# A change to a kernel

A Trainium2 kernel in Tile for eight cores. Each change is traced through the code before it is run; then its result is given, and at the end why.

## The inputs

From the reference program:

~~~python
kernel_name = 'mk_macaron_d1_jaxref_r8_68ff08'
_drawn_inputs = setup_float32
def setup_float32(seed: int=0):
    np.random.seed(seed)
    _w = jnp.asarray
    def _L0_attn_setup():
        import jax, jax.numpy as jnp
        import numpy as np
        D_MODEL = 128
        N_HEADS = 16
        D_K = D_MODEL // N_HEADS
        THETA = 10000.0
        def _rope(x, pos):
            half = D_K // 2
            inv_freq = THETA ** (-jnp.arange(0, half, dtype=jnp.float32) * 2.0 / D_K)
            ang = pos[:, None].astype(jnp.float32) * inv_freq[None, :]
            cos, sin = (jnp.cos(ang), jnp.sin(ang))
            x1, x2 = (x[..., 0::2], x[..., 1::2])
            r1 = x1 * cos - x2 * sin
            r2 = x1 * sin + x2 * cos
            out = jnp.stack([r1, r2], axis=-1).reshape(x.shape)
            return out
        key = jax.random.key(0)
        ks = jax.random.split(key, 5)
        b, s = (4, 256)
        sc = 1.0 / np.sqrt(D_MODEL)
        return {'x': jax.random.normal(ks[0], (b, s, D_MODEL), dtype=jnp.float32), 'Wq': jax.random.normal(ks[1], (D_MODEL, D_MODEL), dtype=jnp.float32) * sc, 'Wk': jax.random.normal(ks[2], (D_MODEL, D_MODEL), dtype=jnp.float32) * sc, 'Wv': jax.random.normal(ks[3], (D_MODEL, D_MODEL), dtype=jnp.float32) * sc, 'Wo': jax.random.normal(ks[4], (D_MODEL, D_MODEL), dtype=jnp.float32) * sc}
    _L0_attn_in = _L0_attn_setup()
    def _L0_ffn_setup():
        import jax, jax.numpy as jnp
        import numpy as np
        B, S, D, F, E = (4, 256, 128, 512, 8)
        LN_EPS = 1e-05
        key = jax.random.key(0)
        ks = jax.random.split(key, 6)
        sc = 0.02
        return {'x': jax.random.normal(ks[0], (B, S, D), dtype=jnp.float32), 'Wr': jax.random.normal(ks[1], (D, E), dtype=jnp.float32) * sc, 'br': jnp.zeros((E,), jnp.float32), 'ln_g': jnp.ones((D,), jnp.float32), 'ln_b': jnp.zeros((D,), jnp.float32), 'W1': jax.random.normal(ks[2], (E, D, F), dtype=jnp.float32) * sc, 'b1': jnp.zeros((E, F), jnp.float32), 'W2': jax.random.normal(ks[3], (E, F, D), dtype=jnp.float32) * sc, 'b2': jnp.zeros((E, D), jnp.float32)}
    _L0_ffn_in = _L0_ffn_setup()
    _d = {'L0_attn_x': _L0_attn_in['x'], 'L0_attn_Wq': _L0_attn_in['Wq'], 'L0_attn_Wk': _L0_attn_in['Wk'], 'L0_attn_Wv': _L0_attn_in['Wv'], 'L0_attn_Wo': _L0_attn_in['Wo'], 'L0_ffn_Wr': _L0_ffn_in['Wr'], 'L0_ffn_br': _L0_ffn_in['br'], 'L0_ffn_ln_g': _L0_ffn_in['ln_g'], 'L0_ffn_ln_b': _L0_ffn_in['ln_b'], 'L0_ffn_W1': _L0_ffn_in['W1'], 'L0_ffn_b1': _L0_ffn_in['b1'], 'L0_ffn_W2': _L0_ffn_in['W2'], 'L0_ffn_b2': _L0_ffn_in['b2']}
    _x0 = _d['L0_attn_x']
    _d['L0_attn_x'] = jax.random.normal(jax.random.fold_in(jax.random.key(0), 1), (4, 1024, 128), dtype=_x0.dtype)
    del _x0
    return _d
def setup_float32(seed=0):
    import zlib
    import numpy as np
    out = dict(_drawn_inputs(seed))
    spreads = {'L0_ffn_br': (0.0, 0.381),
     'L0_ffn_ln_g': (1.0, 0.6),
     'L0_ffn_ln_b': (0.0, 0.8),
     'L0_ffn_b1': (0.0, 0.8),
     'L0_ffn_b2': (0.0, 0.452)}
    factors = {'L0_ffn_Wr': 2.753, 'L0_ffn_W1': 4.869, 'L0_ffn_W2': 3.81}
    for name, (base, spread) in spreads.items():
        noise = np.random.default_rng([zlib.crc32(name.encode()), seed]).standard_normal(out[name].shape)
        drawn = base * np.exp(spread * noise) if base else spread * noise
        out[name] = jnp.asarray(drawn.astype(out[name].dtype))
    for name, factor in factors.items():
        out[name] = (out[name] * factor).astype(out[name].dtype)
    return out
def setup_inputs():
    return {k: jnp.asarray(v).astype(jnp.bfloat16) for k, v in setup_float32(0).items()}
~~~

## The kernel

This version passes the check below.

~~~python
import numpy as np
import ml_dtypes
import concourse.bass as bass
import concourse.tile as tile
from concourse import mybir
from concourse.replica_groups import get_cc_xor_peer_info
BF = mybir.dt.bfloat16
F32 = mybir.dt.float32
I32 = mybir.dt.int32
A = mybir.AluOpType
F = mybir.ActivationFunctionType
X = mybir.AxisListType.X
ET = mybir.EngineType
POOL = ET.Pool
EPS = 1e-5
E = 8
NEG = -1.0e30
SCALE = 1.0 / float(np.sqrt(8.0))
SAFE = 75.0
def input_shard_spec():
    return {"L0_attn_x": (("core_a", "core_b"), None, None)}
def _tables():
    ident = np.eye(128, dtype=np.float32)
    p = np.arange(128)
    desc = np.tile(8.0 - np.arange(8, dtype=np.float32)[None, :], (128, 1))
    hblk = (p[:, None] // 8 == np.arange(16)[None, :]).astype(np.float32)
    cf = np.concatenate([ident, ident - 1.0 / 128.0, desc, hblk], axis=1)
    m16 = np.repeat(hblk[:, :, None], 64, axis=2).reshape(128, 1024)
    cb = np.concatenate([ident, m16, hblk @ hblk.T], axis=1).astype(ml_dtypes.bfloat16)
    sel = np.zeros((8, 8, 128), np.float32)
    for e in range(8):
        sel[e, e, :] = 1.0
    sel = sel.reshape(8, 1024).astype(ml_dtypes.bfloat16)
    inv = 10000.0 ** (-np.arange(4, dtype=np.float64) * 2.0 / 8.0)
    core = np.zeros((2, 128, 1088), np.float32)
    freq = inv[(p % 8) // 2]
    kk = np.arange(64)
    for c in range(2):
        pos = (np.arange(8)[:, None] * 128 + c + 2 * np.arange(64)[None, :]).reshape(-1)
        ang = freq[:, None] * pos[None, :]
        core[c, :, 0:512] = np.cos(ang)
        core[c, :, 512:1024] = np.sin(ang)
        core[c, 0:64, 1024:1088] = np.where(kk[:, None] <= kk[None, :], 0.0, NEG)
        core[c, 64:128, 1024:1088] = np.where(kk[:, None] < kk[None, :] + c, 0.0, NEG)
    return cf, cb, sel, core.astype(ml_dtypes.bfloat16)
def _peer(arm, r_to):
    me = arm.logical
    tgt = me - me % 8 + r_to
    return get_cc_xor_peer_info(me, me ^ tgt, node_id_4=arm.node_id_4)
INF = float("inf")
def _merge(streams, fill, spawned):
    t = 0.0
    live = []
    recent = []
    for g in streams:
        live.append([g, next(g)])
    while live:
        best, bready = None, INF
        for ent in live:
            r = ent[1][0]
            r = r() if callable(r) else r
            if r <= t:
                best = ent
                break
            if r < bready:
                bready, best = r, ent
        else:
            assert bready < INF, "all streams blocked"
            gap = bready - t
            if gap > 0.25:
                recent = [q for q in recent if q[0] > t - 3.0 + gap]
                n = fill(gap, 3400 - sum(q[1] for q in recent))
                recent.append((t, n))
            t = bready
        item = best[1]
        start = t
        recent.append((t, item[2] if len(item) > 2 else item[1] * 1900))
        t = t + item[1]
        try:
            best[1] = best[0].send(start)
        except StopIteration:
            live.remove(best)
        while spawned:
            g = spawned.pop()
            live.insert(0, [g, next(g)])
    return t
def kernel(tc, ins, outs):
    nc = tc.nc
    out = outs[0]
    x_in = ins["L0_attn_x"]
    cf_np, cb_np, sel_np, core_np = _tables()
    cf_d = nc.inline_tensor(cf_np, name="cf_tab")
    cb_d = nc.inline_tensor(cb_np, name="cb_tab")
    sel_d = nc.inline_tensor(sel_np, name="sel_tab")
    core_d = nc.inline_tensor(core_np, name="core_tab")
    PS = bass.MemoryType.PSUM
    with (
        tc.tile_pool(name="const", bufs=1) as cp,
        tc.tile_pool(name="work", bufs=2) as wp,
        tc.tile_pool(name="pp", bufs=12) as ppool,
        tc.tile_pool(name="psS", bufs=2, space=PS) as psS,
        tc.tile_pool(name="psO", bufs=1, space=PS) as psO,
        tc.tile_pool(name="psM", bufs=3, space=PS) as psM,
    ):
        pid = nc.sync.partition_id()
        cpar = nc.sync.snap(pid % 2)
        xv = x_in[0, :, :].rearrange("(t p c) d -> c p t d", t=4, c=2)
        xall = cp.tile([128, 4, 128], BF, name="xall")
        warm = cp.tile([128, 1], F32, name="warm")
        nc.vector.memset(warm[:], 0.0)
        nc.sync.dma_start(out=xall[:], in_=xv[bass.ds(cpar, 1)].rearrange("o p t d -> (o p) t d"))
        cb = cp.tile([128, 1280], BF, name="cb")
        nc.scalar.dma_start(out=cb[:, 0:128], in_=cb_d[:, 0:128])
        wr_b = cp.tile([128, 8], BF, name="wr_b")
        nc.scalar.dma_start(out=wr_b[:], in_=ins["L0_ffn_Wr"][:, :])
        cf = cp.tile([128, 280], F32, name="cf")
        nc.scalar.dma_start(out=cf[:], in_=cf_d[:, :])
        warm2 = cp.tile([128, 1], F32, name="warm2")
        nc.scalar.activation(warm2[:], warm[:], F.Exp)
        sel = cp.tile([128, 1024], BF, name="sel")
        nc.gpsimd.memset(sel[:], 0.0)
        gb_b = cp.tile([128, 2], BF, name="gb_b")
        nc.gpsimd.dma_start(out=gb_b[:, 0:1], in_=ins["L0_ffn_ln_g"][:].rearrange("(p o) -> p o", o=1))
        nc.gpsimd.dma_start(out=gb_b[:, 1:2], in_=ins["L0_ffn_ln_b"][:].rearrange("(p o) -> p o", o=1))
        br_b = cp.tile([128, 8], BF, name="br_b")
        nc.gpsimd.dma_start(out=br_b[:], in_=ins["L0_ffn_br"][:].partition_broadcast(128))
        nc.gpsimd.dma_start(out=sel[0:8, :], in_=sel_d[:, :])
        b1r = cp.tile([128, 512], BF, name="b1r")
        nc.gpsimd.memset(b1r[:], 0.0)
        b2r = cp.tile([8, 128], BF, name="b2r")
        dum = cp.tile([128, 512], BF, name="dum")
        nc.vector.memset(dum[:], 0.0)
        nc.gpsimd.dma_start(out=b1r[0:8, :], in_=ins["L0_ffn_b1"][:, :])
        nc.gpsimd.dma_start(out=b2r[:], in_=ins["L0_ffn_b2"][:, :])
        wqkvo = cp.tile([128, 4, 128], BF, name="wqkvo")
        for i, nm in enumerate(("Wq", "Wk", "Wv", "Wo")):
            nc.sync.dma_start(out=wqkvo[:, i, :], in_=ins["L0_attn_" + nm][:, :])
        w1 = []
        for q in range(4):
            a = cp.tile([128, 2, 512], BF, name=f"w1_{q}")
            nc.sync.dma_start(out=a[:], in_=ins["L0_ffn_W1"][2 * q : 2 * q + 2, :, :].rearrange("e d f -> d e f"))
            w1.append(a)
        w2t = [cp.tile([128, 4, 4, 128], BF, name=f"w2_{q}") for q in range(2)]
        for q in range(2):
            nc.sync.dma_start(
                out=w2t[q][:], in_=ins["L0_ffn_W2"][4 * q : 4 * q + 4, :, :].rearrange("e (p c) d -> p e c d", c=4)
            )
        ct = cp.tile([128, 1088], BF, name="ct")
        nc.sync.dma_start(out=ct[:], in_=core_d[bass.ds(cpar, 1), :, :].rearrange("o p f -> (o p) f"))
        nc.sync.dma_start(out=cb[:, 128:1280], in_=cb_d[:, 128:1280])
        identf = cf[:, 0:128]
        cmat = cf[:, 128:256]
        desc8 = cf[:, 256:264]
        hblk = cf[:, 264:280]
        identb = cb[:, 0:128]
        m16 = cb[:, 128:1152].rearrange("p (j q) -> p j q", j=16)
        cmask = ct[:, 1024:1088]
        bmask = cb[:, 1152:1280]
        nhalf = cp.tile([128, 8], F32, name="nhalf")
        nc.vector.memset(nhalf[:], -0.5)
        eighth = cp.tile([128, 1], F32, name="eighth")
        nc.vector.memset(eighth[:], 0.125)
        one4 = cp.tile([128, 1], F32, name="one4")
        nc.vector.memset(one4[:], 1.0)
        powd = cp.tile([128, 1], F32, name="powd")
        nc.gpsimd.tensor_tensor(out=powd[:], in0=one4[:], in1=nhalf[:, 0:1], op=A.pow)
        ln2 = cp.tile([128, 1], F32, name="ln2")
        nc.vector.memset(ln2[:], float(np.log(2.0)))
        QK = [cp.tile([128, 2, 3, 64], BF, name=f"QK{t}") for t in range(4)]
        V = [cp.tile([128, 2, 16, 9], BF, name=f"V{t}") for t in range(4)]
        G = [cp.tile([128, 8, 128], BF, name=f"G{t}") for t in range(4)]
        x1 = [cp.tile([128, 128], F32, name=f"x1_{t}") for t in range(4)]
        x2 = [cp.tile([128, 128], F32, name=f"x2_{t}") for t in range(4)]
        for t in range(4):
            nc.vector.memset(G[t][:, 1:8, :], 0.0)
            nc.vector.memset(V[t][0:64, :, :, 8:9], 1.0)
        wr = cp.tile([128, 8], F32, name="wr")
        nc.scalar.copy(wr[:], wr_b[:])
        gb = cp.tile([128, 2], F32, name="gb")
        nc.scalar.copy(gb[:], gb_b[:])
        br = cp.tile([128, 8], F32, name="br")
        nc.scalar.copy(br[:], br_b[:])
        def dummy(n):
            dp = psO.tile([128, 512], F32, name="dp", tag="o")
            for _ in range(n):
                nc.tensor.matmul(dp[:], lhsT=dum[:, 0:128], rhs=dum[:], start=True, stop=True)
            return 512 * n
        def bankM():
            return psM.tile([128, 512], F32, name="bm", tag="m")
        def router(lps, sc, nt):
            small = lambda nm: wp.tile([128, nt, 8], F32, name=nm, tag=f"{nm}{nt}")
            bc = lambda ap: ap.unsqueeze(2).to_broadcast([128, nt, 8])
            L2 = small("L2")
            val = small("val")
            ex = small("ex")
            ex2 = small("ex2")
            m2 = wp.tile([128, nt], F32, name="m2", tag=f"m2{nt}")
            mx = wp.tile([128, nt], F32, name="mx", tag=f"mx{nt}")
            ssum = wp.tile([128, nt], F32, name="ssum", tag=f"ssum{nt}")
            rs = wp.tile([128, nt], F32, name="rs", tag=f"rs{nt}")
            oh = wp.tile([128, nt, 8], BF, name="oh", tag=f"oh{nt}")
            ghb = wp.tile([128, nt, 8], BF, name="ghb", tag=f"ghb{nt}")
            ohg = small("ohg")
            if nt == 1:
                nc.vector.scalar_tensor_tensor(out=L2[:, 0, :], in0=lps[:, 0, :], scalar=sc, in1=br[:], op0=A.mult, op1=A.add)
                nc.vector.reduce_max(out=mx[:], in_=L2[:], axis=X)
                nc.vector.scalar_tensor_tensor(out=val[:, 0, :], in0=L2[:, 0, :], scalar=mx[:], in1=desc8, op0=A.is_equal, op1=A.mult)
                nc.vector.reduce_max(out=m2[:], in_=val[:], axis=X)
                nc.vector.tensor_scalar(out=oh[:, 0, :], in0=val[:, 0, :], scalar1=m2[:], scalar2=None, op0=A.is_equal)
            else:
                L = small("L")
                nc.vector.tensor_tensor(out=L[:], in0=lps, in1=bc(sc), op=A.mult)
                nc.vector.tensor_tensor(out=L2[:], in0=L[:], in1=br[:].unsqueeze(1).to_broadcast([128, nt, 8]), op=A.add)
                nc.vector.reduce_max(out=mx[:], in_=L2[:], axis=X)
                eq = small("eq")
                nc.vector.tensor_tensor(out=eq[:], in0=L2[:], in1=bc(mx[:]), op=A.is_equal)
                nc.vector.tensor_tensor(out=val[:], in0=eq[:], in1=desc8.unsqueeze(1).to_broadcast([128, nt, 8]), op=A.mult)
                nc.vector.reduce_max(out=m2[:], in_=val[:], axis=X)
                nc.vector.tensor_tensor(out=oh[:], in0=val[:], in1=bc(m2[:]), op=A.is_equal)
            def gate():
                nc.gpsimd.tensor_tensor(out=ex[:], in0=L2[:], in1=bc(mx[:]), op=A.subtract)
                nc.scalar.activation(ex2[:], ex[:], F.Exp, bias=ln2[:])
                nc.vector.reduce_sum(out=ssum[:], in_=ex2[:], axis=X)
                nc.vector.reciprocal(out=rs[:], in_=ssum[:])
                nc.vector.tensor_tensor(out=ohg[:], in0=oh[:], in1=bc(rs[:]), op=A.mult)
                nc.gpsimd.tensor_tensor(out=ghb[:], in0=oh[:], in1=bc(rs[:]), op=A.mult)
                return ohg
            def gate_t(gT):
                gp = psM.tile([8, 512], BF, name="gtp", tag="m")
                for i in range(nt):
                    nc.tensor.transpose(gp[:, i * 128 : i * 128 + 128], ghb[:, i, :], identb)
                nc.vector.tensor_copy(out=gT, in_=gp[:, 0 : nt * 128])
            return oh, gate, gate_t
        ev = {}
        spawned = []
        def tail():
            return ("pv", 3) in ev
        def at_ev(*names):
            return lambda: max(ev.get(n, INF) for n in names)
        def layers(nt, ohT, gT, xm_of, ohg_of, finish, hpool, act, pre=None, gate_t=None, wide_ok=False):
            N = nt * 128
            per = 512 // N
            if hpool is psS:
                hb = psS.tile([128, 4, N], F32, name="hps", tag="S")
                hv = [hb[:, c, :] for c in range(4)]
            else:
                bks = [bankM() for _ in range(4 // per)]
                hv = [bks[c // per][:, (c % per) * N : (c % per) * N + N] for c in range(4)]
            u = N * 0.0005
            yield (0.0, 4 * u)
            for c in range(4):
                nc.tensor.matmul(hv[c], lhsT=b1r[:, c::4], rhs=ohT, start=(c % per == 0), stop=False, skip_group_check=True)
            for e in range(8):
                if pre is not None:
                    yield from pre(e)
                if e == 6 and gate_t is not None:
                    yield (0.0, 0.1 * nt)
                    gate_t()
                t = yield (0.0, 4 * u)
                for c in range(4):
                    nc.tensor.matmul(hv[c], lhsT=w1[e // 2][:, e % 2, c::4], rhs=xm_of(e), start=False, stop=(e == 7), skip_group_check=True)
            hs = wp.tile([128, 4, N], BF, name="hs", tag=f"hs{nt}")
            for k in range(4 // per):
                src = hv[k * per].rearrange("p n -> p n") if per == 1 else None
                if hpool is psS:
                    src = hb[:, k * per : k * per + per, :]
                else:
                    src = bks[k][:].rearrange("p (c n) -> p c n", c=per)
                if act and k % 2 == 0:
                    nc.scalar.activation(hs[:, k * per : k * per + per, :], src, F.Relu)
                else:
                    nc.vector.tensor_scalar(out=hs[:, k * per : k * per + per, :], in0=src, scalar1=0.0, scalar2=None, op0=A.max)
            rdy = t + 4 * u + (1.0 if act or nt == 1 else 1.6)
            for i in range(nt):
                sl = slice(i * 128, i * 128 + 128)
                ysel = wp.tile([128, 8, 128], BF, name="ysel")
                for hf in range(2):
                    yp = None
                    for c in range(4):
                        t = yield (rdy, 0.26)
                        if c == 0 and hf == 0:
                            wide = psS.tile([128, 2, 512], F32, name="yps", tag="S") if wide_ok or tail() else None
                        if c == 0:
                            yp = bankM()[:] if wide is None else wide[:, hf, :]
                        nc.tensor.matmul(yp, lhsT=hs[:, c, sl], rhs=w2t[hf][:, :, c, :], start=(c == 0), stop=(c == 3))
                    if hf == 1 and tail():
                        for e in range(4, 8):
                            nc.scalar.activation(ysel[:, e, :], yp[:, (e - 4) * 128 : (e - 3) * 128], F.Copy, scale=ohg_of(i)[:, e : e + 1])
                    else:
                        nc.vector.tensor_tensor(
                            out=ysel[:, 4 * hf : 4 * hf + 4, :], in0=yp.rearrange("p (e d) -> p e d", e=4),
                            in1=ohg_of(i)[:, 4 * hf : 4 * hf + 4].unsqueeze(2).to_broadcast([128, 4, 128]), op=A.mult,
                        )
                spawned.append(combine(i, ysel, gT[:, sl], finish, t + 1.25))
        def combine(i, ysel, gTi, finish, rdy):
            t = yield (rdy, 0.6)
            yb = bankM()[:, 0:128]
            nc.tensor.matmul(yb, lhsT=gTi, rhs=b2r[:], start=True, stop=False)
            for e in range(8):
                nc.tensor.matmul(yb, lhsT=identb, rhs=ysel[:, e, :], start=False, stop=(e == 7))
            finish(i, yb, t + 0.6)
        xm1 = cp.tile([128, 8, 512], BF, name="xm1")
        wT = cp.tile([128, 5, 128], BF, name="wT")
        woT = [cp.tile([64, 2, 128], BF, name=f"woT{h}") for h in range(2)]
        wop = cp.tile([128, 2, 64], BF, name="wop")
        def prep_w():
            pw = psS.tile([128, 4, 128], BF, name="pw", tag="S")
            for i in range(3):
                nc.tensor.transpose(pw[:, i, :], wqkvo[:, i, :], identb)
            for i, dst in ((0, 0), (1, 1), (2, 4)):
                nc.scalar.copy(wT[:, dst, :], pw[:, i, :])
            for i in range(2):
                sv = pw[:, i, :].rearrange("p (i two) -> p i two", two=2)
                dv = wT[:, 2 + i, :].rearrange("p (i two) -> p i two", two=2)
                nc.scalar.mul(dv[:, :, 0], sv[:, :, 1], -1.0)
                nc.scalar.copy(dv[:, :, 1], sv[:, :, 0])
            wov = wqkvo[:, 3, :].rearrange("p (j two d) -> p two j d", two=2, d=8)
            for par in range(2):
                nc.gpsimd.tensor_copy(out=wop[:, par, :].rearrange("p (j d) -> p j d", d=8), in_=wov[:, par])
        def prep_wo():
            pw2 = psM.tile([64, 2, 128], BF, name="pw2", tag="m")
            for par in range(2):
                nc.tensor.transpose(pw2[:, par, :], wop[:, par, :], identb)
            nc.scalar.copy(woT[0][:], pw2[:])
            nc.scalar.copy(woT[1][:], pw2[:])
        ohT1 = cp.tile([128, 512], BF, name="ohT1")
        nc.vector.memset(ohT1[:], 0.0)
        ohT2 = cp.tile([128, 2, 256], BF, name="ohT2")
        nc.gpsimd.memset(ohT2[:], 0.0)
        gT1 = cp.tile([8, 512], BF, name="gT1")
        def front():
            dummy(9)
            wps = bankM()
            nc.tensor.matmul(wps[:, 0:8], lhsT=cmat, rhs=wr[:], start=True, stop=True)
            wrc = cp.tile([128, 2, 8], BF, name="wrc")
            nc.scalar.copy(wrc[:, 0, :], wps[:, 0:8])
            xtp = psS.tile([128, 4, 128], BF, name="xtp", tag="S")
            for i in range(4):
                nc.tensor.transpose(xtp[:, i, :], xall[:, i, :], identb)
            xT = cp.tile([128, 512], BF, name="xT")
            nc.scalar.copy(xT[:], xtp[:].rearrange("p a b -> p (a b)"))
            mv = wp.tile([128, 4, 2], F32, name="mv4")
            ab = wp.tile([128, 2, 4], F32, name="ab4")
            rr = wp.tile([128, 2, 4], F32, name="rr4")
            sts = wp.tile([128, 4, 6], F32, name="st4")
            for i in range(4):
                nc.vector.bn_stats(out=sts[:, i, :], in_=xall[:, i, :])
            for i in range(4):
                nc.vector.bn_aggr(out=mv[:, i, :], in_=sts[:, i, :])
            nc.vector.tensor_scalar(out=ab[:, 0, :], in0=mv[:, :, 1], scalar1=EPS, scalar2=None, op0=A.add)
            nc.gpsimd.tensor_tensor(out=rr[:, 0, :], in0=ab[:, 0, :], in1=nhalf[:, 0:4], op=A.pow)
            nc.vector.tensor_scalar(out=ab[:, 1, :], in0=mv[:, :, 1], scalar1=1.0 + EPS, scalar2=EPS * EPS, op0=A.mult, op1=A.add)
            nc.gpsimd.tensor_tensor(out=rr[:, 1, :], in0=ab[:, 1, :], in1=nhalf[:, 0:4], op=A.pow)
            nc.vector.tensor_tensor(out=wrc[:, 1, :], in0=wps[:, 0:8], in1=wrc[:, 0, :], op=A.subtract)
            prep_w()
            lps = bankM()[:, 0:32].rearrange("p (i e) -> p i e", e=8)
            for i in range(4):
                for k in range(2):
                    nc.tensor.matmul(lps[:, i, :], lhsT=xT[:, i * 128 : i * 128 + 128], rhs=wrc[:, k, :], start=(k == 0), stop=(k == 1))
            dummy(10)
            oh, gate, gate_t = router(lps, rr[:, 0, :], 4)
            nb = wp.tile([128, 4], F32, name="nb4")
            nc.gpsimd.tensor_tensor(out=nb[:], in0=mv[:, :, 0], in1=rr[:, 1, :], op=A.mult)
            nbn = wp.tile([128, 4], F32, name="nbn4")
            nc.gpsimd.tensor_scalar(out=nbn[:], in0=nb[:], scalar1=-1.0, scalar2=None, op0=A.mult)
            zc = cp.tile([128, 4, 128], BF, name="zc")
            for i in range(2):
                nc.scalar.activation(zc[:, i, :], xall[:, i, :], F.Identity, bias=nbn[:, i : i + 1], scale=rr[:, 1, i : i + 1])
            for i in range(2, 4):
                nc.vector.tensor_scalar(
                    out=zc[:, i, :], in0=xall[:, i, :], scalar1=mv[:, i, 0:1], scalar2=rr[:, 1, i : i + 1], op0=A.subtract, op1=A.mult
                )
            prep_wo()
            otp = psM.tile([8, 4, 128], BF, name="otp", tag="m")
            for i in range(4):
                nc.tensor.transpose(otp[:, i, :], oh[:, i, :], identb)
            nc.vector.tensor_copy(out=ohT1[0:8, :], in_=otp[:].rearrange("p a b -> p (a b)"))
            xnT = cp.tile([128, 512], BF, name="xnT4")
            ztp = psS.tile([128, 4, 128], BF, name="ztp", tag="S")
            for i in range(4):
                nc.tensor.transpose(ztp[:, i, :], zc[:, i, :], identb)
            for i in range(2):
                nc.scalar.activation(xnT[:, 256 * i : 256 * i + 256], ztp[:, 2 * i : 2 * i + 2, :].rearrange("p a b -> p (a b)"), F.Identity, bias=gb[:, 1:2], scale=gb[:, 0:1])
            dummy(6)
            mk = cp.tile([128, 4, 512], BF, name="mk4")
            def masks(e):
                if e == 0:
                    for k in range(3):
                        yield from mask1(k)
                elif e + 2 < 8:
                    yield from mask1(e + 2)
            def mask1(e):
                yield (0.0, 0.3)
                mp = bankM()
                nc.tensor.matmul(mp[:], lhsT=sel[:, e * 128 : e * 128 + 128], rhs=ohT1[:], start=True, stop=True)
                if e % 2 == 0:
                    nc.vector.tensor_tensor(out=xm1[:, e, :], in0=mp[:], in1=xnT[:], op=A.mult)
                else:
                    nc.scalar.copy(mk[:, e // 2, :], mp[:])
                    nc.vector.tensor_tensor(out=xm1[:, e, :], in0=mk[:, e // 2, :], in1=xnT[:], op=A.mult)
            return gate, masks, lambda: gate_t(gT1[:])
        sqs = {}
        def qkv(t):
            now = yield (at_ev(("x1", t)), 0.0)
            st = wp.tile([128, 6], F32, name="st")
            nc.vector.bn_stats(out=st[:], in_=x1[t][:])
            mv = wp.tile([128, 2], F32, name="mvq")
            nc.vector.bn_aggr(out=mv[:], in_=st[:])
            ab = wp.tile([128, 1], F32, name="ab2")
            nc.vector.tensor_scalar(out=ab[:], in0=mv[:, 1:2], scalar1=EPS, scalar2=None, op0=A.add)
            rr = wp.tile([128, 1], F32, name="rr2")
            nc.gpsimd.tensor_tensor(out=rr[:], in0=ab[:], in1=nhalf[:, 0:1], op=A.pow)
            xa = wp.tile([128, 128], BF, name="xa")
            nc.vector.tensor_scalar(out=xa[:], in0=x1[t][:], scalar1=mv[:, 0:1], scalar2=rr[:, 0:1], op0=A.subtract, op1=A.mult)
            now = yield (now + 2.0, 0.1)
            xps = psM.tile([128, 128], BF, name="xps", tag="m")
            nc.tensor.transpose(xps[:], xa[:], identb)
            xaT = wp.tile([128, 128], BF, name="xaT")
            nc.scalar.copy(xaT[:], xps[:])
            now = yield (now + 0.6, 0.45)
            qk = psM.tile([128, 4, 128], F32, name="qk", tag="m")
            for i in range(4):
                nc.tensor.matmul(qk[:, i, :], lhsT=wT[:, i, :], rhs=xaT[:], start=True, stop=True)
            vp = psM.tile([64, 2, 128], F32, name="vp", tag="m")
            for hb in range(2):
                nc.tensor.matmul(vp[:, hb, :], lhsT=xaT[:, 64 * hb : 64 * hb + 64], rhs=wT[:, 4, :], start=True, stop=True)
            sq = wp.tile([128, 128], BF, name="sq")
            nc.scalar.activation(sq[:], qk[:, 0, :], F.Square)
            sqs[t] = sq
            ev["sq", t] = now + 0.45 + 0.5
            t1 = wp.tile([128, 2, 128], F32, name="t1")
            t2 = wp.tile([128, 2, 128], F32, name="t2")
            cos = ct[:, t * 128 : t * 128 + 128].unsqueeze(1).to_broadcast([128, 2, 128])
            sin = ct[:, 512 + t * 128 : 640 + t * 128].unsqueeze(1).to_broadcast([128, 2, 128])
            nc.vector.tensor_tensor(out=t1[:], in0=qk[:, 0:2, :], in1=cos, op=A.mult)
            nc.vector.tensor_tensor(out=t2[:], in0=qk[:, 2:4, :], in1=sin, op=A.mult)
            nc.vector.tensor_tensor(out=QK[t][:, :, 0:2, :].rearrange("p h a j -> p a h j"), in0=t1[:].rearrange("p a (h j) -> p a h j", h=2),
                in1=t2[:].rearrange("p a (h j) -> p a h j", h=2), op=A.add)
            nc.scalar.copy(V[t][0:64, :, :, 0:8], vp[:].rearrange("p s (h d) -> p s h d", d=8))
            for arm in tc.SwitchCoreId([POOL], n=128):
                pi = _peer(arm, (arm.logical % 8) ^ 1)
                kw = dict(remote_sem=cc.sems[t], pid=pi.peer_pid, routing_id=pi.peer_routing_id, dma_engine_mask=pi.peer_dma_mask)
                for hb in range(2):
                    cc.remote_dma(QK[t][:, hb, 2, :], QK[t][:, hb, 1, :], **kw)
                cc.remote_dma(V[t][64:128], V[t][0:64], **kw)
            ev["own", t] = now + 0.45 + 1.0
            ev["kv", t] = now + 0.45 + 1.2 + 2.5
        hblkb = cp.tile([128, 16], BF, name="hblkb")
        nc.scalar.copy(hblkb[:], hblk)
        kq = cp.tile([16, 1], F32, name="kq")
        def key_bound():
            now = yield (0.3, 0.1)
            gp = bankM()[:, 0:128]
            nc.tensor.matmul(gp, lhsT=wT[:, 1, :], rhs=wT[:, 1, :], start=True, stop=True)
            gc = cp.tile([128, 128], F32, name="gc")
            nc.vector.tensor_scalar(out=gc[:], in0=gp, scalar1=1.0e3, scalar2=-1.0e3, op0=A.min, op1=A.max)
            gs = cp.tile([128, 128], BF, name="gs")
            nc.gpsimd.tensor_tensor(out=gs[:], in0=gc[:], in1=bmask, op=A.mult)
            now = yield (now + 1.2, 0.1)
            g2 = bankM()[:, 0:128]
            nc.tensor.matmul(g2, lhsT=gs[:], rhs=gs[:], start=True, stop=True)
            g2s = cp.tile([128, 128], BF, name="g2s")
            nc.vector.tensor_copy(out=g2s[:], in_=g2)
            now = yield (now + 0.8, 0.1)
            g4 = bankM()[:, 0:128]
            nc.tensor.matmul(g4, lhsT=g2s[:], rhs=g2s[:], start=True, stop=True)
            g4s = cp.tile([128, 128], F32, name="g4s")
            nc.vector.tensor_copy(out=g4s[:], in_=g4)
            g8 = cp.tile([128, 128], F32, name="g8")
            nc.gpsimd.tensor_tensor(out=g8[:], in0=g4s[:], in1=g4s[:], op=A.mult)
            rsum = cp.tile([128, 1], F32, name="rsum")
            nc.vector.reduce_sum(out=rsum[:], in_=g8[:], axis=X)
            now = yield (now + 2.5, 0.1)
            hp = bankM()
            nc.tensor.matmul(hp[0:16, 0:1], lhsT=hblk, rhs=rsum[:], start=True, stop=True)
            tr8 = cp.tile([16, 1], F32, name="tr8")
            nc.vector.tensor_copy(out=tr8[:], in_=hp[0:16, 0:1])
            root = cp.tile([16, 1], F32, name="root")
            nc.gpsimd.tensor_tensor(out=root[:], in0=tr8[:], in1=eighth[0:16, :], op=A.pow)
            big = cp.tile([16, 1], F32, name="big")
            nc.gpsimd.tensor_scalar(out=big[:], in0=root[:], scalar1=500.0, scalar2=1.0e25, op0=A.is_ge, op1=A.mult)
            rb = cp.tile([16, 1], F32, name="rb")
            nc.gpsimd.tensor_tensor(out=rb[:], in0=root[:], in1=big[:], op=A.add)
            ri = cp.tile([16, 1], F32, name="ri")
            nc.vector.reciprocal(out=ri[:], in_=rb[:])
            nc.vector.tensor_scalar(out=kq[:], in0=ri[:], scalar1=(SAFE / SCALE) ** 2 / 128.0, scalar2=None, op0=A.mult)
            ev["kq"] = now + 1.5
        bqs = {}
        bqh = [cp.tile([128, 4, 16, 64], BF, name=f"bqh{h}") for h in range(2)]
        mxs = cp.tile([16, 4], F32, name="mxs")
        def guard(half):
            for t in (2 * half, 2 * half + 1):
                now = yield (at_ev(("sq", t)), 0.07)
                nps = bankM()[0:16, 0:128]
                nc.tensor.matmul(nps, lhsT=hblkb[:], rhs=sqs[t][:], start=True, stop=True)
                nc.vector.reduce_max(out=mxs[:, t : t + 1], in_=nps, axis=X)
            now = yield (at_ev("kq"), 0.0)
            pr = wp.tile([16, 1], F32, name="pr")
            nc.vector.scalar_tensor_tensor(
                out=pr[:], in0=mxs[:, 2 * half + 1 : 2 * half + 2], scalar=mxs[:, 2 * half : 2 * half + 1], in1=kq[:], op0=A.max, op1=A.is_gt
            )
            now = yield (now + 0.8, 0.05)
            bp = bankM()
            nc.tensor.matmul(bp[0:1, 0:1], lhsT=pr[:], rhs=one4[0:16, :], start=True, stop=True)
            fl = wp.tile([1, 1], I32, name="fl")
            nc.vector.tensor_scalar(out=fl[:], in0=bp[0:1, 0:1], scalar1=1.0, scalar2=None, op0=A.min)
            for t in (2 * half, 2 * half + 1):
                cc.wait_inc(cc.sems[t], 48, acquire=[QK[t][:, 0, 2, :], QK[t][:, 1, 2, :], V[t][64:128]])
            yield (max(now + 0.6, ev["kv", 2 * half + 1]), 0.8)
            bqs[4 * half] = build_bq(4 * half, nc.vector)
            v = nc.values_load(fl[0:1, 0:1], min_val=0, max_val=1)
            with tc.If(v > 0):
                true_max(half)
        def build_bq(s, eng):
            t, hb = s // 2, s % 2
            bq = bqh[s // 4][:, s % 4]
            eng.tensor_tensor(
                out=bq, in0=QK[t][:, hb, 0, :].unsqueeze(1).to_broadcast([128, 16, 64]), in1=m16, op=A.mult
            )
            return bq
        def op_view(ob, hb):
            return ob[:, 144 * hb : 144 * hb + 144].rearrange("p (j v) -> p j v", v=18)
        def normalise(ob, sfx=""):
            at = wp.tile([128, 2, 8, 8], BF, name="at", tag="at" + sfx)
            rz = wp.tile([128, 2, 8], F32, name="rz", tag="rz" + sfx)
            ov = ob[:, 0:288].rearrange("p (s j v) -> p s j v", s=2, v=18)
            for par in range(2):
                ps_ = slice(64 * par, 64 * par + 64)
                nc.vector.reciprocal(out=rz[ps_, :, :], in_=ov[ps_, :, :, 9 * par + 8])
                nc.vector.tensor_tensor(
                    out=at[ps_, :, :, :], in0=ov[ps_, :, :, 9 * par : 9 * par + 8], in1=rz[ps_, :, :].unsqueeze(3).to_broadcast([64, 2, 8, 8]), op=A.mult
                )
            return at
        def proj_t(ob, at, sfx=""):
            aps = ob[0:64, 288:416].bitcast(BF).rearrange("p (s q) -> p s q", s=2)
            for hb in range(2):
                nc.tensor.transpose(aps[:, hb, :], at[:, hb].rearrange("p j d -> p (j d)"), identb)
            aT = wp.tile([64, 2, 128], BF, name="aT", tag="aT" + sfx)
            nc.vector.tensor_copy(out=aT[:], in_=aps)
            return aT
        def proj_o(ob, aT, w):
            wps = ob[:, 0:128]
            for hb in range(2):
                hs_ = slice(64 * hb, 64 * hb + 64)
                for par in range(2):
                    nc.tensor.matmul(wps[hs_, :], lhsT=aT[:, hb, 64 * par : 64 * par + 64], rhs=w[:, par, :], start=(par == 0), stop=(par == 1), skip_group_check=True)
            return wps
        def true_max(half):
            n = 4 * half + 4
            mb = cp.tile([128, n + 3, 2, 64], BF, name=f"mb{half}")
            nc.vector.memset(mb[:, 0 : n - 1], 0.0)
            nc.vector.memset(mb[:, n : n + 3], NEG)
            nc.vector.tensor_copy(out=mb[:, n - 1], in_=cmask.unsqueeze(1).to_broadcast([128, 2, 64]))
            mbf = mb[:].rearrange("p n a q -> p (n a q)")
            osb = cp.tile([128, 4, 8, 18], F32, name=f"osb{half}")
            bqf = bqh[half][:].rearrange("p k h q -> p (k h q)")
            for k in range(1, 4):
                build_bq(4 * half + k, nc.vector)
            osf = osb[:].rearrange("p k j v -> p (k j v)")
            with tc.For_i(0, 32) as i:
                j2 = (i % 8) * 2
                mo = i // 8 * 128
                sp = psS.tile([128, 1024], F32, name="slp", tag="S")
                for kt in range(n):
                    blk = sp[:, kt * 128 : kt * 128 + 128]
                    nc.tensor.matmul(blk, lhsT=mbf[:, bass.ds((kt + 3) * 128 - mo, 128)], rhs=identb, start=True, stop=False, skip_group_check=True)
                    nc.tensor.matmul(
                        blk, lhsT=bqf[:, bass.ds(i * 128, 128)], rhs=QK[kt // 2][:, kt % 2, 1:3, :],
                        start=False, stop=True, skip_group_check=True,
                    )
                mx = wp.tile([128, 1], F32, name="smx")
                nc.vector.reduce_max(out=mx[:], in_=sp[:, 0 : n * 128], axis=X)
                nm = wp.tile([128, 1], F32, name="snm")
                nc.vector.tensor_scalar(out=nm[:], in0=mx[:], scalar1=-SCALE, scalar2=None, op0=A.mult)
                pe = wp.tile([128, 1024], BF, name="spe", bufs=1)
                nc.scalar.activation(pe[:, 0 : n * 128], sp[:, 0 : n * 128], F.Exp, scale=SCALE, bias=nm[:])
                acc = sp[:, 512:530]
                for kt in range(n):
                    tp = sp[:, 64 * kt : 64 * kt + 64].bitcast(BF)
                    nc.tensor.transpose(tp, pe[:, kt * 128 : kt * 128 + 128], identb)
                    pT = wp.tile([128, 128], BF, name="spT")
                    nc.vector.tensor_copy(out=pT[:], in_=tp)
                    nc.tensor.matmul(
                        acc, lhsT=pT[:], rhs=V[kt // 2][:, kt % 2, bass.ds(j2, 2), :], start=(kt == 0), stop=(kt == n - 1), skip_group_check=True,
                    )
                nc.vector.tensor_copy(out=osf[:, bass.ds(i * 18, 18)], in_=acc)
            for i, t in enumerate((2 * half, 2 * half + 1)):
                ob = psS.tile([128, 512], F32, name="obt", tag="S")
                at = normalise(osb[:, 2 * i : 2 * i + 2].rearrange("p s j v -> p (s j v)"), "s")
                wps = proj_o(ob, proj_t(ob, at, "s"), woT[half])
                nc.vector.tensor_tensor(out=x1[t][:], in0=wps, in1=x1[t][:], op=A.add)
            nc.vector.memset(bqf, 0.0)
            for t in (2 * half, 2 * half + 1):
                nc.vector.memset(QK[t][:, :, 0, :], 0.0)
            nc.vector.memset(woT[half][:], 0.0)
        ob_of = {}
        def attention(half):
            units = [(s, kt) for s in range(4 * half, 4 * half + 4) for kt in range(s + 1)]
            pts = {}
            eend = {}
            ns = npv = 0
            act = 0.0
            now = yield (at_ev(("guard", half)), 0.0)
            for k in range(1, 4):
                bqs[4 * half + k] = build_bq(4 * half + k, nc.vector if k == 1 else nc.gpsimd)
            bqt = {4 * half + k: now + (0.0, 1.0, 2.6, 4.9)[k] for k in range(4)}
            n = len(units)
            def rs():
                if ns >= n or ns >= npv + 10:
                    return INF
                r = bqt[units[ns][0]]
                return max(r, eend[ns - 2] + 0.05) if ns >= 2 else r
            def rp():
                if npv >= ns:
                    return INF
                s, kt = units[npv]
                r = eend[npv] + 0.1
                if kt == 0 and s % 2 == 0 and s > 0:
                    r = max(r, ev.get(("ob", s // 2 - 1), INF))
                return r
            while npv < n:
                nxt_s = rs() <= rp()
                dg = ns < n and units[ns][0] == units[ns][1]
                now = yield ((lambda: min(rs(), rp())), (0.95 if dg else 0.47) if nxt_s else 0.24, (2048 if dg else 1024) if nxt_s else 144)
                if rs() <= now:
                    s, kt = units[ns]
                    tk, hk = kt // 2, kt % 2
                    sp = psS.tile([128, 2, 512], F32, name="sp", tag="S")
                    for g in range(2):
                        if kt == s:
                            nc.tensor.matmul(
                                sp[:, g, :], lhsT=identb, rhs=cmask.unsqueeze(1).to_broadcast([128, 8, 64]), start=True, stop=False, skip_group_check=True
                            )
                    for g in range(2):
                        nc.tensor.matmul(
                            sp[:, g, :], lhsT=QK[tk][:, hk, 1:3, :].rearrange("p a j -> p (a j)"), rhs=bqs[s][:, 8 * g : 8 * g + 8, :],
                            start=(kt != s), stop=True, skip_group_check=True,
                        )
                    pt = ppool.tile([128, 16, 64], BF, name="pt")
                    nc.scalar.activation(pt[:], sp[:].rearrange("p g f -> p (g f)"), F.Exp, scale=SCALE)
                    pts[ns] = pt
                    act = max(act, now + 0.3 + 0.25) + 1.06
                    eend[ns] = act
                    ns += 1
                else:
                    s, kt = units[npv]
                    tk, hk, t = kt // 2, kt % 2, s // 2
                    if kt == 0 and s % 2 == 0:
                        ob_of[t] = psO.tile([128, 512], F32, name="ob", tag="o")
                    op = op_view(ob_of[t], s % 2)
                    pt = pts.pop(npv)
                    for j in range(8):
                        nc.tensor.matmul(
                            op[:, j, :], lhsT=pt[:, 2 * j : 2 * j + 2, :], rhs=V[tk][:, hk, 2 * j : 2 * j + 2, :],
                            start=(kt == 0 and j == 0 and s % 2 == 0), stop=(kt == s), skip_group_check=True,
                        )
                    npv += 1
                    if s % 2 == 1 and kt == s:
                        ev["pv", t] = now + 0.4
        def fin_att(t):
            now = yield (at_ev(("pv", t)), 0.0)
            ob = ob_of[t]
            at = normalise(ob)
            now = yield (now + 1.0, 0.15)
            aT = proj_t(ob, at)
            now = yield (now + 0.55, 0.2)
            wps = proj_o(ob, aT, woT[t // 2])
            nc.vector.tensor_tensor(out=x2[t][:], in0=wps, in1=x1[t][:], op=A.add)
            ev["ob", t] = now + 0.6
            ev["x2", t] = now + 0.6
        def moe2(tiles):
            nt = len(tiles)
            N = 128 * nt
            last = 3 in tiles
            now = yield (at_ev(*[("x2", t) for t in tiles]), 0.0)
            mv = wp.tile([128, nt, 2], F32, name="mv", tag=f"mv{nt}")
            for i, tt in enumerate(tiles):
                st = wp.tile([128, 6], F32, name="st")
                nc.vector.bn_stats(out=st[:], in_=x2[tt][:])
                nc.vector.bn_aggr(out=mv[:, i, :], in_=st[:])
            ab = wp.tile([128, 2, nt], F32, name="ab", tag=f"ab{nt}")
            nc.vector.tensor_scalar(out=ab[:, 0, :], in0=mv[:, :, 1], scalar1=1.0 + EPS, scalar2=EPS * EPS, op0=A.mult, op1=A.add)
            nc.vector.tensor_scalar(out=ab[:, 1, :], in0=mv[:, :, 1], scalar1=EPS, scalar2=None, op0=A.add)
            rr = wp.tile([128, 2, nt], F32, name="rr", tag=f"rr{nt}")
            nc.gpsimd.tensor_tensor(out=rr[:], in0=ab[:], in1=nhalf[:, 0 : 2 * nt].rearrange("p (a b) -> p a b", a=2), op=A.pow)
            z = wp.tile([128, nt, 128], F32, name="z", tag=f"z{nt}")
            for i, tt in enumerate(tiles):
                nc.vector.tensor_scalar(
                    out=z[:, i, :], in0=x2[tt][:], scalar1=mv[:, i, 0:1], scalar2=rr[:, 0, i : i + 1], op0=A.subtract, op1=A.mult
                )
            sA = wp.tile([128, nt], F32, name="sA", tag=f"sA{nt}")
            nc.gpsimd.tensor_tensor(out=sA[:], in0=rr[:, 1, :], in1=ab[:, 0, :], op=A.mult)
            sB = wp.tile([128, nt], F32, name="sB", tag=f"sB{nt}")
            nc.gpsimd.tensor_tensor(out=sB[:], in0=sA[:], in1=rr[:, 0, :], op=A.mult)
            now = yield (now + 2.2 + 0.6 * nt, 0.27 * nt)
            zps = bankM()
            for i in range(nt):
                nc.tensor.transpose(zps[:, i * 128 : i * 128 + 128], z[:, i, :], identf)
            zT = wp.tile([128, N], F32, name="zT", tag=f"zT{nt}")
            nc.vector.tensor_copy(out=zT[:], in_=zps[:, 0:N])
            xnT = wp.tile([128, N], BF, name="xnT", tag=f"xnT{nt}")
            nc.vector.tensor_scalar(out=xnT[:], in0=zps[:, 0:N], scalar1=gb[:, 0:1], scalar2=gb[:, 1:2], op0=A.mult, op1=A.add)
            now = yield (now + 0.4 * nt + 0.8, 0.1 * nt)
            lps = bankM()[:, 0 : 8 * nt].rearrange("p (i e) -> p i e", e=8)
            for i in range(nt):
                nc.tensor.matmul(lps[:, i, :], lhsT=zT[:, i * 128 : i * 128 + 128], rhs=wr[:], start=True, stop=True)
            oh, gate, gate_t = router(lps, sB[:] if nt > 1 else sB[:, 0:1], nt)
            now = yield (now + 1.5 + 0.5 * nt, 0.1 * nt)
            otp = psM.tile([8, 512], BF, name="otp", tag="m")
            for i in range(nt):
                nc.tensor.transpose(otp[:, i * 128 : i * 128 + 128], oh[:, i, :], identb)
            ohT = ohT2[:, tiles[0] // 2, 128 * (tiles[0] % 2) : 128 * (tiles[0] % 2) + N]
            nc.vector.tensor_copy(out=ohT[0:8, :], in_=otp[:, 0:N])
            gT = wp.tile([8, N], BF, name="gT", tag=f"gT{nt}")
            ohg = gate()
            xm = wp.tile([128, 8, N], BF, name="xm", tag=f"xm{nt}", bufs=1 if nt > 1 else 2)
            ne = 512 // N
            rdy = [now + 0.7]
            xmr = {}
            def masks(e):
                if e % ne == 0:
                    n0 = e if e == 0 else e + ne
                    for e0 in ([0, ne] if e == 0 else [e + ne]):
                        if e0 >= 8:
                            continue
                        t = yield (rdy[0], 0.3)
                        mp = bankM()[:].rearrange("p (e n) -> p e n", e=ne)
                        for k in range(ne):
                            nc.tensor.matmul(mp[:, k, :], lhsT=sel[:, (e0 + k) * 128 : (e0 + k) * 128 + 128], rhs=ohT, start=True, stop=True)
                        if tail() and e0 // ne % 2 == 1:
                            mk = wp.tile([128, ne, N], BF, name="mkt")
                            nc.scalar.copy(mk[:], mp)
                            mp = mk[:]
                        nc.vector.tensor_tensor(
                            out=xm[:, e0 : e0 + ne, :], in0=mp, in1=xnT[:].unsqueeze(1).to_broadcast([128, ne, N]), op=A.mult
                        )
                        xmr[e0] = t + 1.2
                    yield (xmr[e], 0.0)
            def finish(i, yb, te):
                t = tiles[i]
                nc.vector.tensor_tensor(out=G[t][:, 0, :], in0=yb, in1=x2[t][:], op=A.add)
                gather(t)
            yield from layers(nt, ohT, gT[:], lambda e: xm[:, e, :], lambda i: ohg[:, i, :], finish, psM, last, masks, lambda: gate_t(gT[:]))
        def gather(t):
            for arm in tc.SwitchCoreId([POOL], n=128):
                me = arm.logical % 8
                if me == 0:
                    tot = 0
                    for r in range(1, 8):
                        a = get_cc_xor_peer_info(arm.logical + r, r, node_id_4=arm.node_id_4)
                        tot += bin(a.peer_dma_mask).count("1")
                    cc.wait_inc(cc.sems[4 + t], tot, acquire=[G[t][:, 1:8, :]])
                else:
                    pi = _peer(arm, 0)
                    cc.remote_dma(
                        G[t][:, me, :], G[t][:, 0, :], remote_sem=cc.sems[4 + t],
                        pid=pi.peer_pid, routing_id=pi.peer_routing_id, dma_engine_mask=pi.peer_dma_mask,
                    )
            ov = out[:, :, :].rearrange("b (t p c) d -> t p b (c d)", t=4, c=2)
            nc.sync.dma_start(out=ov[t], in_=G[t][:].rearrange("p (b c) d -> p b (c d)", c=2))
        shared = [QK[t][:, hb, 2, :] for t in range(4) for hb in range(2)] + [V[t][64:128] for t in range(4)] + [G[t][:, 1:8, :] for t in range(4)]
        with tc.collective(replica_groups=[list(range(8))], shared_outs=shared, sems=8) as cc:
            def fin1(half):
                def f(i, yb, te):
                    t = 2 * half + i
                    nc.vector.tensor_tensor(out=x1[t][:], in0=yb, in1=xall[:, t, :], op=A.add)
                    ev["x1", t] = te + 0.4
                return f
            with tc.manual_schedule(engines={ET.PE, ET.DVE, ET.Activation}):
                gate1, masks1, gt1 = front()
            with tc.manual_schedule(engines={ET.PE, ET.Activation}):
                ohg1 = gate1()
                A_, B_ = slice(0, 256), slice(256, 512)
                def m1b():
                    yield (0.0, 0.0)
                    yield from layers(2, ohT1[:, B_], gT1[:, B_], lambda e: xm1[:, e, B_], lambda i: ohg1[:, 2 + i, :], fin1(1), psS, True)
                def guards():
                    yield from guard(0)
                    ev["guard", 0] = 0.0
                    yield from guard(1)
                    ev["guard", 1] = 0.0
                def fill(gap, short):
                    if short <= 0:
                        return 0
                    if not ob_of or ("x2", 3) in ev:
                        n = min(int(gap * 0.6 / 0.26), -(-int(short) // 512))
                        return dummy(n) if n > 0 else 0
                    if ("x2", max(ob_of)) in ev:
                        return 0
                    ob = ob_of[max(ob_of)]
                    n = min(int(gap * 0.6 / 0.05), -(-int(short) // 96))
                    for _ in range(n):
                        nc.tensor.matmul(ob[:, 416:512], lhsT=dum[:, 0:128], rhs=dum[:, 0:96], start=False, stop=False, skip_group_check=True)
                    return 96 * n
                _merge([
                    moe2([3]), attention(0), attention(1), fin_att(0), fin_att(1), fin_att(2), fin_att(3), guards(),
                    qkv(0), qkv(1), qkv(2), qkv(3),
                    key_bound(),
                    layers(2, ohT1[:, A_], gT1[:, A_], lambda e: xm1[:, e, A_], lambda i: ohg1[:, i, :], fin1(0), psS, True, masks1, gt1, True),
                    m1b(), moe2([0, 1]), moe2([2]),
                ], fill, spawned)
~~~

## The check

Each version is built for the chip and then run in the instruction-level simulator with its race detector on. The run must end, and the outputs must be finite and agree with the reference within bounds. A version can fail by a data race, a semaphore race, a deadlock, NaN or inf, wrong values, a read of memory that it has not written, or a refusal by the build. The simulator fills memory that was never written with NaN and refuses most reads of bytes that still belong to an earlier tile. Tile gives a tile its slot at its first write; tiles of one tag take their slots in the order in which the code first writes them, while other ready work may be reordered; a deadlock over slots is found when the kernel is built. The race detector takes semaphore waits and drains, with what follows from them, as order. Queue order serves between TensorE's matmuls and transposes, except in the row-tile case below; on another engine it does not order a compute instruction's write after an earlier compute instruction's read, whatever the distance. It also counts as data races, when nothing orders them, two engines on one PSUM bank and 32-partition quadrant, reads included; two matmuls from different row tiles of one tiling mode into one bank and quadrant; and two Pool instructions in which different Q7 cores both read or both write the same 16 partitions, the cores being counted from each operand's start partition. A wait on an engine's compute instruction covers its earlier compute instructions. Most reads of SBUF or PSUM bytes last written under another tensor's name are refused, padding included.

## Change 1, to the kernel above

~~~diff
--- before.py
+++ after.py
@@ -270,6 +270,7 @@
                     nc.scalar.activation(hs[:, k * per : k * per + per, :], src, F.Relu)
                 else:
                     nc.vector.tensor_scalar(out=hs[:, k * per : k * per + per, :], in0=src, scalar1=0.0, scalar2=None, op0=A.max)
+            ev.setdefault("L2A", t + 4 * u)
             rdy = t + 4 * u + (1.0 if act or nt == 1 else 1.6)
             for i in range(nt):
                 sl = slice(i * 128, i * 128 + 128)
@@ -278,10 +279,8 @@
                     yp = None
                     for c in range(4):
                         t = yield (rdy, 0.26)
-                        if c == 0 and hf == 0:
-                            wide = psS.tile([128, 2, 512], F32, name="yps", tag="S") if wide_ok or tail() else None
                         if c == 0:
-                            yp = bankM()[:] if wide is None else wide[:, hf, :]
+                            yp = (psS.tile([128, 512], F32, name="yps", tag="S") if hf == 0 and (wide_ok or tail()) else bankM())[:]
                         nc.tensor.matmul(yp, lhsT=hs[:, c, sl], rhs=w2t[hf][:, :, c, :], start=(c == 0), stop=(c == 3))
                     if hf == 1 and tail():
                         for e in range(4, 8):
@@ -772,7 +771,7 @@
                 ohg1 = gate1()
                 A_, B_ = slice(0, 256), slice(256, 512)
                 def m1b():
-                    yield (0.0, 0.0)
+                    yield (at_ev("L2A"), 0.0)
                     yield from layers(2, ohT1[:, B_], gT1[:, B_], lambda e: xm1[:, e, B_], lambda i: ohg1[:, 2 + i, :], fin1(1), psS, True)
                 def guards():
                     yield from guard(0)
@@ -793,9 +792,8 @@
                         nc.tensor.matmul(ob[:, 416:512], lhsT=dum[:, 0:128], rhs=dum[:, 0:96], start=False, stop=False, skip_group_check=True)
                     return 96 * n
                 _merge([
-                    moe2([3]), attention(0), attention(1), fin_att(0), fin_att(1), fin_att(2), fin_att(3), guards(),
-                    qkv(0), qkv(1), qkv(2), qkv(3),
-                    key_bound(),
+                    moe2([3]), qkv(0), qkv(1), qkv(2), qkv(3), guards(), key_bound(),
+                    fin_att(0), fin_att(1), fin_att(2), fin_att(3), m1b(), attention(0), attention(1),
                     layers(2, ohT1[:, A_], gT1[:, A_], lambda e: xm1[:, e, A_], lambda i: ohg1[:, i, :], fin1(0), psS, True, masks1, gt1, True),
-                    m1b(), moe2([0, 1]), moe2([2]),
+                    moe2([0, 1]), moe2([2]),
                 ], fill, spawned)
~~~

### Trace

**Step 1. The hunks.**
- Hunk 1: `ev.setdefault("L2A", t + 4 * u)` records the end of the first expert loop. It touches only the Python event table.
- Hunk 2: the two-bank `wide` tile goes. `hf == 0` takes a one-bank `yps` from `psS` tag "S" if `wide_ok or tail()`; every other half takes `bankM()` (psM, tag "m", 3 slots).
- Hunk 3: `m1b` starts at `at_ev("L2A")` instead of 0.0.
- Hunk 4: the stream list is reordered. `m1b()` now stands ahead of attention and of the A-half `layers`; `qkv` and `guards` move up, `fin_att` goes ahead of `attention`.

**Step 2. Space and shapes of hunk 2.** `psS` still has 2 slots sized by `sp` at 4 KiB (2 banks). 4 + 1 + 3 = 8 banks, unchanged. `yps` [128,512] F32 is 2 KiB, one bank, and `yp.rearrange("p (e d) -> p e d", e=4)` still sees 512 columns. Each half has its own `start=(c == 0)` in its own bank. The two operand forms are legal.

**Step 3. Is the event set before its reader?** `m1b` yields the lambda from `at_ev`, which returns INF while "L2A" is missing. Only `layers` sets it; the A stream is ready at 0.0 and sets it after its e=7 group. `_merge` sends `start` and has already advanced its own t by 4u, so L2A equals the merge's current time. `m1b` is ready at once, while A yields `rdy` 1.0 later. All eight `xm1` masks were emitted by A's `masks` (e=5 emits mask 7) and `gate_t` at e=6, so `m1b` reads written data.

**Step 4. Run the merge from there.** With N=256, u=0.128 and 4u=0.512. `m1b` runs its bias group and eight expert groups, each yield `(0.0, 4*u)`, and stands before A in the list. Its nine groups take about 4.6 while A waits, though A's `rdy` passes after 1.0. Let zero be the end of m1b's last group; its own `rdy` is then 1.0.
- A, i=0, hf=0: starts 0, .26, .52, .78, ending 1.04.
- m1b is now ready and ahead of A. i=0: eight matmuls, last start 2.86; `combine` is spawned with rdy 4.11.
- m1b, i=1, hf=0: 3.12 to 4.16. Then the combine of m1b's i=0 runs 4.16 to 4.76, and `fin1(1)` sets `ev["x1", 2]` to about 5.16.
- m1b, i=1, hf=1 ends at 5.80; its combine has rdy 6.79.
- A, i=0, hf=1: 5.80 to 6.84; its combine has rdy 7.83.
- Combine of m1b's i=1: 6.84 to 7.44, so x1[3] is at 7.84.
- Combine of A's i=0: about 8.06 to 8.66, so x1[0] is at about 9.06.

So x1 becomes ready in the order 2, 3, 0, 1.

**Step 5. Does `ysel` run out of slots in that order?** It has 2 slots in `wp`. A's first `ysel` stays open while m1b writes its i=0 and i=1 tiles; the third first write needs a slot. The combine of m1b's i=0 is emitted on PE right after i=1 hf=0 and depends on nothing later, so its slot comes free. Slots come from a free pool, so A's open slot is not required. This one does not block.

**Step 6. PSUM slots while these interleave.** In tag "S", m1b's `hb` and one A `yps` make two, and attention cannot start before guard 0. In tag "m", the tiles open across yields are at most one A `yp` and one m1b `yp`. `qk` and `vp` then share the third slot: the readers of `qk` do not depend on `vp`, so `qk` is released and `vp` follows. No cycle here.

**Step 7. What follows from qkv(2) and qkv(3) running first?** Carrying step 4 on:
- qkv(2) starts after 5.16, its transpose goes at about 7.44, and its last stage at about 8.66. There it emits `nc.scalar.activation(sq[:], qk[:, 0, :], F.Square)` and `sqs[t] = sq`.
- qkv(3) starts at 8.66, transposes at about 10.67, and its last stage comes at about 11.27.
- qkv(0) starts at 9.11, transposes at about 11.11; its last stage is due at about 11.7, and A's second combine goes in front of it.

The third-stage order is 2, 3, 0, then 1.

`sq = wp.tile([128, 128], BF, name="sq")` has the default tag `sq`, and `wp` has `bufs=2`. First writes: sq of t=2 takes one slot, sq of t=3 takes the other, sq of t=0 needs a release.

**Step 8. Who releases sq[2] and sq[3]?** Their only reader is `nc.tensor.matmul(nps, lhsT=hblkb[:], rhs=sqs[t][:], ...)` in `guard(half)`. `guards()` does `yield from guard(0)` first and only then `guard(1)`. Guard 0 begins with `yield (at_ev(("sq", t)), 0.07)` for t=0, then t=1. Its matmuls read sq[0] and sq[1], and are emitted on PE before guard 1's matmuls for t=2 and t=3. The Python merge itself completes, since `ev["sq", 0]` is an estimated number set at emission.

The instructions then depend so:
- the ACT Square into sq[0] waits for a free `sq` slot;
- both slots belong to sq[2] and sq[3], released only by guard 1's PE matmuls;
- PE is under `manual_schedule`, so these come after guard 0's `nps` matmul in its order;
- that matmul reads sq[0].

This closes a cycle. ACT is under `manual_schedule` too, so the Square cannot be passed over usefully either.

**Step 9. Could a small timing shift avoid it?** The merge uses fixed numbers in Python, so emission order is fixed at build. Even 2, 0, 3, 1 would leave sq[1] waiting behind sq[2] and sq[3]. Only an order such as 2, 0, 1, 3 would escape, and there qkv(3) would have to lag qkv(1). But x1[1] needs A's i=1 combine (rdy about 11.66), by when qkv(3) has already emitted. In the earlier list A's tiles could lead and t=0, 1 were consumed by guard 0 before t=2, 3 wanted the slots.

**Step 10. Remaining places.** `hs2` has two tiles, A's and m1b's, with readers emitted in time. In the tail, hf=1 now takes `bankM()` while moe2 banks may be held; the exact late schedule is not needed given the earlier cycle. The semaphores `cc.sems[t]` are per t, so the order of sends does not mix them.

**Step 11. Weighing.** The slot cycle on `sq` is certain on the fixed emission order and is met while slots are assigned, before anything runs. No race or wrong value can be met earlier. The forecast is a deadlock over the two `sq` slots, found when the kernel is built.

Verdict before the run: it deadlocks (chance of passing: 5 in 100).

### Result

The version deadlocked.

~~~text
concourse.bass_interp.DeadlockException: Deadlock detected!
Tile sq_1879 (needed by I-1880, InstActivation from kernel.py::427) is waiting for a slot of tag 'sq' (without tag= or offset=, a tile's tag is its name) of pool 'work' (bufs=2); all of that tag's slots are held by sq_1465, sq_605.
If the tiles on a line above must be live at the same time, raise bufs= for their tag or give some of them another tag.
Core 0, ins I-1883, InstTensorTensor from kernel.py::434 deadlocked waiting for instruction I-1880, InstActivation from kernel.py::427 to complete in instruction I-1883
Core 0, ins I-1884, InstTensorTensor from kernel.py::435 deadlocked waiting for instruction I-1880, InstActivation from kernel.py::427 to complete in instruction I-1884
Core 0, ins I-1884, InstTensorTensor from kernel.py::435 deadlocked waiting for instruction I-1883, InstTensorTensor from kernel.py::434 to start in instruction I-1884
Core 0, ins I-1885, InstTensorTensor from kernel.py::436 deadlocked waiting for instruction I-1883, InstTensorTensor from kernel.py::434 to complete in instruction I-1885
Core 0, ins I-1885, InstTensorTensor from kernel.py::436 deadlocked waiting for instruction I-1884, InstTensorTensor from kernel.py::435 to complete in instruction I-1885
Core 0, ins I-1886, InstTensorCopy from kernel.py::438 deadlocked waiting for instruction I-1880, InstActivation from kernel.py::427 to start in instruction I-1886
Core 0, ins I-1887, BassTileSwitchBlock from kernel.py::439 deadlocked waiting for instruction I-1885, InstTensorTensor from kernel.py::436 to complete in instruction I-1887
Core 0, ins I-1887, BassTileSwitchBlock from kernel.py::439 deadlocked waiting for instruction I-1886, InstTensorCopy from kernel.py::438 to complete in instruction I-1887
Core 0, ins I-2275, InstMatmult from kernel.py::494 deadlocked waiting for instruction I-1880, InstActivation from kernel.py::427 to complete in instruction I-2275
Core 0, ins I-2276, InstTensorReduce from kernels/t
~~~

## Trying a fix

Steps 7 and 8 found this fault. `sq_1879` is the third `sq`; `sq_605` and `sq_1465` hold both slots of pool 'work', and guard 0's matmul I-2275 waits for I-1880. Four slots keep the new stream order; reordering the guards would disturb more.

~~~diff
--- before.py
+++ after.py
@@ -424,5 +424,5 @@
             for hb in range(2):
                 nc.tensor.matmul(vp[:, hb, :], lhsT=xaT[:, 64 * hb : 64 * hb + 64], rhs=wT[:, 4, :], start=True, stop=True)
-            sq = wp.tile([128, 128], BF, name="sq")
+            sq = wp.tile([128, 128], BF, name="sq", bufs=4)
             nc.scalar.activation(sq[:], qk[:, 0, :], F.Square)
             sqs[t] = sq
~~~

Only four `sq` tiles exist, one per token tile, so no Square can wait for a guard to free its slot. The cost is 512 bytes per partition. The new risk lies later: both guards now follow closely, so attention(1) may hold ten of the 12 `pt` slots beside attention(0), and moe2 streams share three psM banks. The estimated times leave at most about ten `pt` tiles live, and moe2([0, 1]) stands ahead of moe2([2]), so a pass is more likely. Chance of passing: 74 in 100.

The patched version passed the check.

The run confirms that four slots for `sq` end the deadlock; it was in the simulator, not on a chip. The patch cures the fault, keeps the whole change and gives up only 512 bytes per partition. "`sq_1879` is the third `sq`" is false by a hand recount of `_merge`: the third, `sq_1465`, already holds a slot, and `sq_1879` is the fourth.

## Why change 1 failed

The rule, slots per tag, is in the message: a first write waits for a slot that a tile's last access frees, for `sq` its read in a guard, and under `manual_schedule` the PE readers keep the order in which the code emits them.

In the passing kernel the same `sq` line was protected by the A half standing before `m1b()` in the list, so tiles 0 and 1 came first.

On a chip. The build stops while the instructions are being ordered, so no program exists and nothing reaches a chip.

The trace in hindsight. The forecast was right; step 8's cycle decided it, though by a hand recount of `_merge` with the wrong tile stuck. Step 7 is false: "qkv(3) starts at 8.66". At 8.66 qkv(2) is ready and earlier in the list and takes 0.45; at 9.11 qkv(0) goes first, then qkv(3). Both are due at 11.11, and qkv(0) leads: its last stage starts at 12.26, qkv(3)'s at 12.71, not "11.27". So "The third-stage order is 2, 3, 0, then 1" should read 2, 0, 3, 1. Its "sq of t=3 takes the other, sq of t=0 needs a release" is false too: t=0 takes the other slot, and t=3 takes it after guard 0's first matmul.

Step 8's "the ACT Square into sq[0] waits" and "that matmul reads sq[0]" should name sq[1], which is read by guard 0's second `nps` matmul; sq[2] and sq[3] hold the slots. Step 9's "by when qkv(3) has already emitted" is false at 11.66, since its Square comes at 12.71; still before qkv(1)'s. Its aside on 2, 0, 3, 1 was the actual case. Step 10's "`hs2` has two tiles, A's and m1b's" is false: `moe2([0, 1])` also has `nt` of 2, so its `hs` is a third tile of that tag. The deadlock does not turn on it. The deadlock leaves step 10's late PSUM doubt open; the patched version keeps that `bankM()` line and passed, which settles it.

To carry over. When a change reorders generator streams under a fixed engine order, list for each rotating tag the order of first writes against the order in which readers release slots, and compare the tiles live at once with `bufs`.
